# A change to a kernel

A Trainium2 kernel in Tile for eight cores. Each change is traced through the code before it is run; then its result is given, and at the end why.

## The inputs

From the reference program:

~~~python
kernel_name = 'mk_adaln_d1_jaxref_r4_151434'
_drawn_inputs = setup_float32
def setup_float32(seed: int=0):
    np.random.seed(seed)
    _w = jnp.asarray
    def _L0_attn_setup():
        import jax, jax.numpy as jnp
        import numpy as np
        import math
        B, S, DIM, HEADS = (2, 512, 256, 16)
        def _alibi_slopes(n_heads):
            def pow2_slopes(n):
                start = 2 ** (-2 ** (-(math.log2(n) - 3)))
                return [start * start ** i for i in range(n)]
            if math.log2(n_heads).is_integer():
                slopes = pow2_slopes(n_heads)
            else:
                closest = 2 ** math.floor(math.log2(n_heads))
                slopes = pow2_slopes(closest)
                slopes += pow2_slopes(2 * closest)[0::2][:n_heads - closest]
            return np.asarray(slopes, dtype=np.float32).reshape(n_heads, 1, 1)
        key = jax.random.key(0)
        k1, k2, k3 = jax.random.split(key, 3)
        x = jax.random.normal(k1, (B, S, DIM), dtype=jnp.float32)
        W_qkv = jax.random.normal(k2, (3 * DIM, DIM), dtype=jnp.float32) * 0.02
        W_o = jax.random.normal(k3, (DIM, DIM), dtype=jnp.float32) * 0.02
        return {'x': x, 'W_qkv': W_qkv, 'W_o': W_o}
    _L0_attn_in = _L0_attn_setup()
    def _L0_ffn_setup():
        import jax, jax.numpy as jnp
        import numpy as np
        D_MODEL = 256
        D_HIDDEN = 1024
        N_EXPERTS = 8
        B, S = (2, 512)
        key = jax.random.key(0)
        ks = jax.random.split(key, 4)
        sd = 1.0 / np.sqrt(D_MODEL)
        sh = 1.0 / np.sqrt(D_HIDDEN)
        return {'x': jax.random.normal(ks[0], (B, S, D_MODEL), dtype=jnp.float32), 'Wg': jax.random.normal(ks[1], (D_MODEL, N_EXPERTS), dtype=jnp.float32) * sd, 'bg': jnp.zeros((N_EXPERTS,), dtype=jnp.float32), 'W1': jax.random.normal(ks[2], (N_EXPERTS, D_MODEL, D_HIDDEN), dtype=jnp.float32) * sd, 'b1': jnp.zeros((N_EXPERTS, D_HIDDEN), dtype=jnp.float32), 'W2': jax.random.normal(ks[3], (N_EXPERTS, D_HIDDEN, D_MODEL), dtype=jnp.float32) * sh, 'b2': jnp.zeros((N_EXPERTS, D_MODEL), dtype=jnp.float32)}
    _L0_ffn_in = _L0_ffn_setup()
    _L0_c = _w((lambda *s: np.random.randn(*s).astype(np.float32) * 0.05)(2, 256))
    _L0_wmod = _w((lambda *s: np.random.randn(*s).astype(np.float32) * 0.05)(256, 6 * 256) * 256 ** (-0.5))
    _d = {'L0_attn_x': _L0_attn_in['x'], 'L0_attn_W_qkv': _L0_attn_in['W_qkv'], 'L0_attn_W_o': _L0_attn_in['W_o'], 'L0_ffn_Wg': _L0_ffn_in['Wg'], 'L0_ffn_bg': _L0_ffn_in['bg'], 'L0_ffn_W1': _L0_ffn_in['W1'], 'L0_ffn_b1': _L0_ffn_in['b1'], 'L0_ffn_W2': _L0_ffn_in['W2'], 'L0_ffn_b2': _L0_ffn_in['b2'], 'L0_c': _L0_c, 'L0_wmod': _L0_wmod}
    _x0 = _d['L0_attn_x']
    _d['L0_attn_x'] = jax.random.normal(jax.random.fold_in(jax.random.key(0), 1), (2, 2048, 256), dtype=_x0.dtype)
    del _x0
    return _d
def setup_float32(seed=0):
    import zlib
    import numpy as np
    out = dict(_drawn_inputs(seed))
    spreads = {'L0_ffn_bg': (0.0, 0.1), 'L0_ffn_b1': (0.0, 0.465), 'L0_ffn_b2': (0.0, 0.321)}
    factors = {'L0_attn_W_qkv': 3.097, 'L0_attn_W_o': 3.676}
    for name, (base, spread) in spreads.items():
        noise = np.random.default_rng([zlib.crc32(name.encode()), seed]).standard_normal(out[name].shape)
        drawn = base * np.exp(spread * noise) if base else spread * noise
        out[name] = jnp.asarray(drawn.astype(out[name].dtype))
    for name, factor in factors.items():
        out[name] = (out[name] * factor).astype(out[name].dtype)
    return out
def setup_inputs():
    return {k: jnp.asarray(v).astype(jnp.bfloat16) for k, v in setup_float32(0).items()}
~~~

## The kernel

This version passes the check below. Parts that the changes do not touch are left out, as marked.

~~~python
import numpy as np
import ml_dtypes
import concourse.bass as bass
from concourse import mybir
BF = mybir.dt.bfloat16
F32 = mybir.dt.float32
AF = mybir.ActivationFunctionType
OP = mybir.AluOpType
AX = mybir.AxisListType
ET = mybir.EngineType
NPBF = ml_dtypes.bfloat16
B, S, D, H, HD = 2, 2048, 256, 16, 16
E, HID = 8, 1024
CAP = 128
EPS = 1e-5
SLOPES = [2.0 ** (-0.5 * (h + 1)) for h in range(H)]
NB = [1, 1, 2, 2, 3, 4, 6, 8, 16, 16, 16, 16, 16, 16, 16, 16]
def input_shard_spec():
    return {
        "L0_attn_x": ("core_a", None, None),
        "L0_c": ("core_a", None),
    }
def head_units(nb):
    groups = [(j,) for j in range(8)] + [(8, 9), (10, 11), (12, 13, 14, 15)]
    units = []
    for grp in groups:
        unit, o = [], 0
        for j in grp:
            if j < nb:
                unit.append((j, o, 512 - 32 * j))
                o += 512 - 32 * j
        if unit:
            units.append(unit)
    return units
def rounds_of(t):
    banks = [(t, g, u) for g in range(4) for u in head_units(NB[4 * t + g])]
    banks.sort(key=lambda z: (z[2][0][0], z[1]))
    return [banks[i:i + 2] for i in range(0, len(banks), 2)]
def consts(nc):
    c = {}
# ... lines 41 to 43 left out
    c["slots"] = np.tile(np.concatenate([2.0 ** e * (128 + np.arange(CAP)) for e in range(E)]), (128, 1))
    c["pow2"] = np.tile(2.0 ** np.arange(E), (128, 1))
    c["ramp"] = np.tile(np.arange(8, 0, -1, dtype=np.float32), (128, 1))
# ... lines 47 to 57 left out
    c["eye32"] = np.tile(np.eye(32, dtype=np.float32), (4, 1))
# ... lines 59 to 63 left out
    big = np.concatenate([c[n] for n in order], 1).astype(NPBF)
    p = np.arange(128)[None, :]
    i = np.arange(128)[:, None] % 32
    mask = np.stack([np.where(p > 4 * i + r, -30000.0, 0.0) for r in range(4)]).astype(np.float32)
    colv = np.zeros((128, 1), np.float32)
# ... lines 69 to 79 left out
    f = np.concatenate([np.eye(128, dtype=np.float32), colv, lim, mk, mq], 1)
    k = np.arange(512)[None, :]
    maskx = np.stack([np.where(k > 4 * pos[:, None] + r, -1e30, 0.0) for r in range(4)]).astype(np.float32)
    return (nc.inline_tensor(maskx.astype(NPBF), "cmaskx"), nc.inline_tensor(big, "cbig"), offs, nc.inline_tensor(bias.astype(NPBF), "cbias"),
            nc.inline_tensor(mask.astype(NPBF), "cmask"), nc.inline_tensor(f, "cf32"))
def kernel(tc, ins, outs):
# ... lines 86 to 91 left out
    with tc.sbuf_pool(name="w", bufs=1) as wp, tc.sbuf_pool(name="tmp", bufs=3) as tp, \
            tc.sbuf_pool(name="pp", bufs=6) as pp, tc.psum_pool(name="ps", bufs=1) as ps, \
            tc.tile_pool(name="dr", bufs=1, space=bass.MemoryType.DRAM) as dr:
        def sb(shape, dt, name, tag=None):
            return wp.tile(shape, dt, name=name, tag=tag or name)
        def big():
            return ps.tile([128, 2, 512], F32, name="S", tag="S", bufs=3)
        def bigb():
            return ps.tile([128, 2, 512], BF, name="Sb", tag="S", bufs=3)
        def small():
            return ps.tile([128, 512], F32, name="O", tag="O", bufs=1)
        def accum():
            return ps.tile([128, 512], F32, name="A", tag="A", bufs=1)
# ... lines 105 to 121 left out
        KT = [sb([128, S], BF, f"KT{t}") for t in range(4)]
        KW = [128 * max(NB[4 * t:4 * t + 4]) for t in range(4)]
        for t in range(4):
            (nc.vector if t < 2 else nc.gpsimd).memset(KT[t][:, 0:KW[t]], 0.0)
        xv = x[0].rearrange("(t p r) d -> p t r d", r=4, p=128)
        xkv = x[0].rearrange("(t p) d -> p t d", p=128)
# ... lines 128 to 153 left out
        def cst(n):
            o, w = offs[n]
            return cbig[:, o:o + w]
        ident, tri, ones, slots = cst("ident"), cst("tri"), cst("ones"), cst("slots")
# ... lines 158 to 166 left out
        QT = [sb([128, 512], BF, f"QT{t}") for t in range(4)]
        Va = sb([128, 4, 4, H, 32], BF, "Va")
        V = [Va[:, c] for c in range(4)]
# ... lines 170 to 180 left out
        woT = sb([128, 4, D + 3 * E], BF, "woT")
        w3 = sb([128, 2, 3, E], BF, "w3")
        w2f = sb([128, 4, E], F32, "w2f")
        xqT = sb([128, 2, 512], BF, "xqT")
        wk8 = sb([128, 2, 128], BF, "wk8")
        cs = sb([128, E], F32, "cs")
        nm = sb([128, 160], F32, "nm")
        wgf = sb([128, 2, E], F32, "wgf")
        wgm = sb([128, 2, E], F32, "wgm")
        sb3 = sb([128, 2, 3], BF, "sb3")
        sbB = sb([128, 2, 3, 128], BF, "sbB")
        lgb = sb([128, E], F32, "lgb")
        b1T = sb([128, 64], F32, "b1T")
        def mod_cols(lo, hi):
            pm = small()
            for n in range(lo, hi):
                for k in range(2):
                    nc.tensor.matmul(pm[:, 3 * n:3 * n + 3], wm[:, k, 128 * n:128 * n + 128], sparts[:, k, :],
                                     start=(k == 0), stop=(k == 1))
            nc.vector.tensor_reduce(modT[:, lo:hi], pm[:, 3 * lo:3 * hi].rearrange("p (n t) -> p n t", t=3), AX.X, OP.add)
        def gate(dst, src, shape, nm):
            sg = tp.tile(shape, F32, name="sg" + nm, tag="yt" if nm == "b" else "sga", bufs=2)
            nc.vector.tensor_scalar(sg[:], src, 0.0, 2.0, OP.is_ge, OP.mult)
            ab = tp.tile(shape, F32, name="ab" + nm, tag="yt" if nm == "b" else "aba", bufs=2)
            cp = tp.tile(shape, F32, name="cp" + nm, bufs=1)
            nc.vector.tensor_copy(cp[:], src)
            nc.vector.scalar_tensor_tensor(ab[:], cp[:], -1.0, cp[:], OP.mult, OP.max)
            nc.vector.tensor_scalar(ab[:], ab[:], 0.25, None, OP.max)
            nc.vector.scalar_tensor_tensor(dst, sg[:], -1.0, ab[:], OP.add, OP.mult)
        def ln_stats(src, nt, nm):
            st = tp.tile([128, nt, 6], F32, name="st" + nm)
            mv = tp.tile([128, nt, 2], F32, name="mv" + nm)
            for t in range(nt):
                nc.vector.bn_stats(st[:, t, :], src[:, t, :])
            for t in range(nt):
                nc.vector.bn_aggr(mv[:, t, :], st[:, t, :])
            return mv, nt, nm
        def ln_rs(mv, nt, nm):
            ve = tp.tile([128, nt], F32, name="ve" + nm)
            nc.vector.tensor_scalar(ve[:], mv[:, :, 1], EPS, None, OP.add)
            rs = tp.tile([128, nt], F32, name="rs" + nm)
            nc.gpsimd.tensor_tensor(rs[:], ve[:], negh[:, 0:nt], OP.pow)
            return mv, rs, nt, nm
        def ln_nb(mv, rs, nt, nm):
            nb_ = tp.tile([128, nt], F32, name="nb" + nm)
            nc.vector.scalar_tensor_tensor(nb_[:], mv[:, :, 0], -1.0, rs[:], OP.mult, OP.mult)
            return rs, nb_
        def ln_fin(*a):
            return ln_nb(*ln_rs(*a))
        def ln_norm(src, rs, nb_, engs):
            xn = tp.tile([128, 4, D], BF, name="xn", bufs=3)
            for t in range(4):
                engs[t].tensor_scalar(xn[:, t, :], src[:, t, :], rs[:, t:t + 1], nb_[:, t:t + 1], OP.mult, OP.add)
            return xn
        def ln_T(xn, dst, pts=None):
            if pts is None:
                pt = ps.tile([128, 2, 512], BF, name="pt", tag="O", bufs=1)
                halves = [pt[:, 0, :], pt[:, 1, :]]
            else:
                halves = [p[:] for p in pts]
            for dh in range(2):
                for t in range(4):
                    nc.tensor.transpose(halves[dh][:, 128 * t:128 * t + 128], xn[:, t, 128 * dh:128 * dh + 128], ident)
            for dh in range(2):
                if pts is not None and dh == 0:
                    nc.scalar.activation(dst[:, dh, :], halves[dh], AF.Identity, bias=modT[:, dh:dh + 1], scale=modT[:, 2 + dh:3 + dh])
                else:
                    nc.vector.tensor_scalar(dst[:, dh, :], halves[dh], modT[:, 2 + dh:3 + dh], modT[:, dh:dh + 1], OP.mult, OP.add)
        def q_proj(t, pq=None, act=False):
            pq = pq or small()[:]
            for dh in range(2):
                nc.tensor.matmul(pq, wqkT[:, dh, t, :], hTq[:, dh, :], start=(dh == 0), stop=(dh == 1))
            if act:
                nc.scalar.activation(QT[t][:], pq, AF.Identity, bias=colv, scale=HD ** -0.5)
            else:
                nc.vector.tensor_scalar(QT[t][:], pq, HD ** -0.5, colv, OP.mult, OP.add)
        def k_proj(t, c, pk=None, full=False):
            w = 512 if full else min(512, KW[t] - 512 * c)
            if w <= 0:
                return
            pk = pk or small()[:]
            for dh in range(2):
                nc.tensor.matmul(pk[:, 0:w], wqkT[:, dh, 4 + t, :], hT[c][:, dh, 0:w], start=(dh == 0), stop=(dh == 1))
            cs = slice(512 * c, 512 * c + w)
            nc.vector.tensor_tensor(KT[t][:, cs], pk[:, 0:w], KT[t][:, cs], OP.add)
        def v_proj(c, half):
            pv = small()
            for uu in range(2):
                u = 2 * half + uu
                for dh in range(2):
                    nc.tensor.matmul(pv[:, 256 * uu:256 * uu + 256], hT[c][:, dh, 128 * u:128 * u + 128],
                                     wvT[:, dh, :], start=(dh == 0), stop=(dh == 1))
            nc.vector.tensor_copy(V[c][:, 2 * half:2 * half + 2, :, 0:16].rearrange("p u h c -> p (u h) c"),
                                  pv[:].rearrange("p (h c) -> p h c", c=16))
# ... lines 275 to 278 left out
        rmax, rmin = sb([128, 4], F32, "rmax"), sb([128, 4], F32, "rmin")
        due, step = [[] for _ in range(80)], [0]
        seen = {(t, g): 0 for t in range(4) for g in range(4)}
        def qk(n):
            rd = rounds[n]
            S_[n] = sp = big()
            for i in range(4):
                for a, (t, g, u) in enumerate(rd):
                    if i < len(u):
                        j, o, w = u[i]
                        nc.tensor.matmul(sp[:, a, o:o + w], KT[t][32 * g:32 * g + 32, 128 * j:128 * j + 128],
                                         QT[t][32 * g:32 * g + 32, 32 * j:512], start=True, stop=False)
                for a, (t, g, u) in enumerate(rd):
                    if i < len(u):
                        o = u[i][1]
                        nc.tensor.matmul(sp[:, a, o:o + 32], maskt[32 * g:32 * g + 32, :], eye32[32 * g:32 * g + 32, :],
                                         start=False, stop=True)
            P_[n] = P = pp.tile([128, 2, 512], BF, name="P")
            fill = [u[-1][1] + u[-1][2] for _, _, u in rd]
            if len(rd) == 2 and fill[0] == fill[1]:
                nc.scalar.activation(P[:, :, 0:fill[0]], sp[:, :, 0:fill[0]], AF.Exp)
            else:
                for a, f in enumerate(fill):
                    nc.scalar.activation(P[:, a, 0:f], sp[:, a, 0:f], AF.Exp)
        def pv(ns):
            todo = []
            for i in range(4):
                for n in ns:
                    for a, (t, g, u) in enumerate(rounds[n]):
                        if i < len(u):
                            todo.append((n, a, t, g, u[i]))
            todo.sort(key=lambda z: z[2])
            for n, a, t, g, (j, o, w) in todo:
                if t not in acc_:
                    acc_[t] = accum()
                seen[t, g] += 1
                left[t] -= 1
                nc.tensor.matmul(acc_[t][32 * g:32 * g + 32, 32 * j:512], V[j // 4][:, j % 4, 4 * t + g, :],
                                 P_[n][:, a, o:o + w], start=(j == 0), stop=(seen[t, g] == NB[4 * t + g]),
                                 tile_position=(0, 32 * g), skip_group_check=True)
                if t == 3:
                    leftq[j // 4] -= 1
                    if leftq[j // 4] == 0:
                        quarter(j // 4)
                elif left[t] == 0:
                    src = sb([128, 512], F32, f"accs{t}", f"xk{t}")
                    nc.vector.tensor_copy(src[:], acc_[t][:])
                    norm_start(t, src)
        def norm_start(t, src):
            da = dr.tile([4, 512], F32, name=f"da{t}")
            cd = sb([128, 16], F32, f"cd{t}")
            nc.sync.dma_start(out=da[:], in_=src[:].rearrange("(g c) q -> g c q", c=32)[:, 16, :])
            nc.sync.dma_start(out=cd[:], in_=da[:].rearrange("g (a k) -> (g a) k", k=16))
            due[max(step[0] + 3, 16 + 2 * t)].append(lambda: norm_mid(t, src, cd))
        def norm_mid(t, src, cd):
            nc.vector.reciprocal(cd[:], cd[:])
            nc.vector.tensor_reduce(rmax[:, t:t + 1], cd[:], AX.X, OP.max)
            nc.vector.tensor_reduce(rmin[:, t:t + 1], cd[:], AX.X, OP.min)
            db = dr.tile([4, 512], F32, name=f"db{t}")
            bd = tp.tile([128, 512], F32, name="bd", bufs=1)
            nc.sync.dma_start(out=db[:].rearrange("g (a k) -> (g a) k", k=16), in_=cd[:])
            for g in range(4):
                nc.sync.dma_start(out=bd[32 * g:32 * g + 32, :], in_=db[g:g + 1, :].to_broadcast([32, 512]))
            due[step[0] + 2].append(lambda: nc.gpsimd.tensor_tensor(OnT[:, t, :], src[:], bd[:], OP.mult))
        def quarter(q):
            cs = slice(128 * q, 128 * q + 128)
            if q == 0:
                den_[3] = sb([128, 512], F32, "den3", "xk3")
            dq = den_[3][:, cs]
            aq = tp.tile([128, 128], F32, name="aq", bufs=2)
            nc.vector.tensor_copy(aq[:], acc_[3][:, cs])
            def rest():
                nc.vector.stream_shuffle(dq, aq[:], [16] * 32)
                nc.vector.reciprocal(dq, dq)
                nc.vector.tensor_tensor(OnT[:, 3, cs], aq[:], dq, OP.mult)
            norms.append(rest)
            if q < 2:
                due[step[0] + 1].append(lambda: route_a(q, small()))
                due[step[0] + 2].append(lambda: run(route_b(q, nc.gpsimd)))
                due[step[0] + 3].append(lambda: route_c(q, small()))
        def prep_ga():
            mod_cols(4, 6)
            gate(gaT[:], modT[:, 4:6], [128, 2], "a")
            for n in range(2):
                nc.vector.tensor_scalar(wop[:, n, :, :, 0:16].rearrange("p t g c -> p (t g) c"),
                                        won[:, n, :].rearrange("p (h c) -> p h c", c=16), gaT[:, n:n + 1], None, OP.mult)
        def prep_wo(half):
            pwo = ps.tile([128, 512], BF, name="pwo", tag="O", bufs=1)
            for tt in range(2):
                for n in range(2):
                    nc.tensor.transpose(pwo[:, 256 * tt + 128 * n:256 * tt + 128 * n + 128],
                                        wop[:, n, 2 * half + tt].rearrange("p g c -> p (g c)"), ident)
            nc.vector.tensor_copy(woT[:, 2 * half:2 * half + 2, 0:D], pwo[:].rearrange("p (t n) -> p t n", n=D))
        def prep_b():
            mod_cols(6, 10)
            nc.vector.tensor_scalar(modT[:, 8:10], modT[:, 8:10], 1.0, None, OP.add)
            nc.gpsimd.tensor_copy(wgf[:], wg[:])
            for k in range(2):
                nc.gpsimd.tensor_scalar(wgm[:, k, :], wgf[:, k, :], cbT[:, k:k + 1], None, OP.mult)
            split3([w3[:, :, i, :] for i in range(3)], wgm[:], [128, 2, E], "w")
            split3([sb3[:, :, i] for i in range(3)], sbT, [128, 2], "s")
            nc.gpsimd.tensor_copy(sbB[:], sb3[:].unsqueeze(3).to_broadcast([128, 2, 3, 128]))
        def split3(parts, src, shape, nm_):
            rest = tp.tile(shape, F32, name="sp" + nm_, bufs=1)
            nc.gpsimd.tensor_copy(parts[0], src)
            nc.gpsimd.tensor_tensor(rest[:], src, parts[0], OP.subtract)
            nc.gpsimd.tensor_copy(parts[1], rest[:])
            nc.gpsimd.tensor_tensor(rest[:], rest[:], parts[1], OP.subtract)
            nc.gpsimd.tensor_copy(parts[2], rest[:])
        def prep_lgb():
            plb = small()
            for k in range(2):
                for i in range(3):
                    nc.tensor.matmul(plb[:, 0:E], sbB[:, k, i, :], wg[:, k, :], start=(k + i == 0), stop=False)
            nc.tensor.matmul(plb[:, 0:E], ones[0:1, :], bgr[:], start=False, stop=True)
            for k in range(2):
                nc.tensor.matmul(plb[:, E:4 * E], ones, w3[:, k].rearrange("p i e -> p (i e)"), start=(k == 0), stop=(k == 1))
            nc.vector.tensor_copy(lgb[:], plb[:, 0:E])
            nc.vector.tensor_reduce(cs[:], plb[:, E:4 * E].rearrange("p (i e) -> p e i", e=E), AX.X, OP.add)
        def prep_w2():
            pw2_ = small()
            for t in range(4):
                for n in range(2):
                    nc.tensor.matmul(pw2_[:, 24 * t:24 * t + 24], wop[:, n, t].rearrange("p g c -> p (g c)"),
                                     w3[:, n].rearrange("p i e -> p (i e)"), start=(n == 0), stop=(n == 1))
            nc.vector.tensor_reduce(w2f[:], pw2_[:, 0:96].rearrange("p (t i e) -> p t e i", t=4, e=E), AX.X, OP.add)
            split3([woT[:, :, D + E * i:D + E * i + E] for i in range(3)], w2f[:], [128, 4, E], "o")
        def prep_xqT():
            px = ps.tile([128, 2, 512], BF, name="px", tag="O", bufs=1)
            for n in range(2):
                for u in range(4):
                    nc.tensor.transpose(px[:, n, 128 * u:128 * u + 128], xq[:, u, 128 * n:128 * n + 128], ident)
            nc.vector.tensor_copy(xqT[:], px[:])
        def prep_sq(t):
            sqs[t] = tp.tile([128, 512], BF, name="sq", bufs=2)
            nc.gpsimd.tensor_tensor(sqs[t][:], QT[t][:], QT[t][:], OP.mult)
        def prep_b1():
            pb1 = ps.tile([128, 64], BF, name="pb1", tag="O", bufs=1)
            nc.tensor.transpose(pb1[:], b1n[:], ident[0:64, 0:64])
            nc.vector.tensor_copy(b1T[:], pb1[:])
        def prep_gb():
            pgb = small()
            for k in range(2):
                for q in range(3):
                    nc.tensor.matmul(pgb[:, 0:256], spb[:, k, q, :], wm[:, k, 1280:1536], start=(k + q == 0), stop=(k + q == 3))
            gate(gb[:], pgb[:, 0:256], [128, D], "b")
        xn, st_, sqs = {}, {}, {}
        def task_T(c):
            return lambda: ln_T(xn[c], hT[c])
        def task_k(t, c):
            return lambda: k_proj(t, c)
        def task_v(c):
            return lambda: (v_proj(c, 0), v_proj(c, 1))
        def task_s(c):
            def run():
                mv = ln_stats(xk[c], 4, "k")
                xn[c] = ln_rs(*mv)
            return run
        def task_sh(c, half):
            def run():
                if half == 0:
                    st_[c] = (tp.tile([128, 4, 6], F32, name="stk"), tp.tile([128, 4, 2], F32, name="mvk"))
                st, mv = st_[c]
                for t in (2 * half, 2 * half + 1):
                    nc.vector.bn_stats(st[:, t, :], xk[c][:, t, :])
                for t in (2 * half, 2 * half + 1):
                    nc.vector.bn_aggr(mv[:, t, :], st[:, t, :])
                if half:
                    xn[c] = ln_rs(mv, 4, "k")
            return run
        def task_n(c):
            def run():
                mv, rs, _, _ = xn[c]
                mr = tp.tile([128, 4], F32, name="mr")
                nc.gpsimd.tensor_scalar(mr[:], mv[:, :, 0], -1.0, None, OP.mult)
                nc.gpsimd.tensor_tensor(mr[:], mr[:], rs[:], OP.mult)
                xn[c] = tp.tile([128, 4, D], BF, name="xn", bufs=3)
                for t in range(4):
                    nc.gpsimd.tensor_scalar(xn[c][:, t, :], xk[c][:, t, :], rs[:, t:t + 1], mr[:, t:t + 1], OP.mult, OP.add)
            return run
        def v(c, h):
            return lambda: v_proj(c, h)
        def q(t):
            return lambda: q_proj(t)
        k = task_k
        steps = [[q(2)], [k(2, 0), task_sh(2, 0)], [task_T(1), task_sh(2, 1), task_n(2)], [k(1, 1)], [v(1, 0), task_sh(3, 0)],
                 [v(1, 1), task_sh(3, 1), task_n(3)], [k(2, 1)], [q(3)], [k(3, 0)], [task_T(2)], [k(2, 2), prep_ga], [v(2, 0), prep_xqT],
                 [task_T(3), lambda: prep_wo(0)], [k(2, 3), prep_b], [v(2, 1), lambda: prep_wo(1)], [v(3, 0), prep_w2], [v(3, 1), prep_lgb],
                 [k(3, 1)], [lambda: prep_sq(0)], [k(3, 2), lambda: prep_sq(1)], [], [k(3, 3)]]
        lim = cf[:, 129:145]
        x1 = sb([128, 4, D], F32, "x1")
        xn2b = sb([128, 4, D], BF, "xn2b")
        lgr = sb([128, 4, E], F32, "lgr")
        oh = sb([128, 4, E], F32, "oh")
        ohb = sb([128, 4, E], BF, "ohb")
        ohp = sb([128, 4, E], F32, "ohp")
        posm = sb([128, 4, E], F32, "posm")
        code = sb([128, 4], F32, "code")
        Pd = {}
        PT = [sb([128, E, 128], BF, f"PT{u}", f"xk{u}") for u in range(4)]
        ln2 = {}
        def route_a(u, pa, on=None):
            on, us = on or OnT, slice(128 * u, 128 * u + 128)
            for t in range(4):
                nc.tensor.matmul(pa[:, 0:D + 24], on[:, t, us], woT[:, t, :], start=(t == 0), stop=False)
            for n in range(2):
                nc.tensor.matmul(pa[:, D:D + 24], xqT[:, n, us], w3[:, n].rearrange("p i e -> p (i e)"), start=False, stop=(n == 1))
            nc.vector.tensor_tensor(x1[:, u, :], pa[:, 0:D], xq[:, u, :], OP.add)
            nc.vector.tensor_reduce(lgr[:, u, :], pa[:, D:D + 24].rearrange("p (i e) -> p e i", e=E), AX.X, OP.add)
            ln2[u] = ln_rs(*ln_stats(x1[:, u:u + 1, :], 1, "2"))
        def run(*gens):
            gens = list(gens)
            while gens:
                gens = [g for g in gens if next(g, gens) is not gens]
        def route_b(u, eng):
            rs, nb_ = ln_nb(*ln2[u])
            yield
            if eng is nc.scalar:
                nc.scalar.activation(xn2b[:, u, :], x1[:, u, :], AF.Identity, bias=nb_[:], scale=rs[:])
            else:
                eng.tensor_scalar(xn2b[:, u, :], x1[:, u, :], rs[:], nb_[:], OP.mult, OP.add)
            cl = tp.tile([128, E], F32, name="cl", bufs=2)
            nc.vector.scalar_tensor_tensor(cl[:], cs[:], nb_[:], lgb[:], OP.mult, OP.add)
            yield
            nc.vector.scalar_tensor_tensor(lgr[:, u, :], lgr[:, u, :], rs[:], cl[:], OP.mult, OP.add)
            yield
            mx = tp.tile([128, 2], F32, name="mx", bufs=2)
            nc.vector.tensor_reduce(mx[:, 0:1], lgr[:, u, :], AX.X, OP.max)
            yield
            nc.vector.scalar_tensor_tensor(oh[:, u, :], lgr[:, u, :], mx[:, 0:1], ramp, OP.is_equal, OP.mult)
            yield
            nc.vector.tensor_reduce(mx[:, 1:2], oh[:, u, :], AX.X, OP.max)
            yield
            nc.vector.tensor_scalar(ohb[:, u, :], oh[:, u, :], mx[:, 1:2], None, OP.is_equal)
            yield
            nc.vector.scalar_tensor_tensor(ohp[:, u, :], oh[:, u, :], mx[:, 1:2], pow2, OP.is_equal, OP.mult)
            yield
        def route_c(u, pp_):
            for v_ in range(u + 1):
                nc.tensor.matmul(pp_[:, 0:E], tri if v_ == u else ones, ohb[:, v_, :], start=(v_ == 0), stop=(v_ == u))
            ct = tp.tile([128, E], F32, name="ct", bufs=2)
            nc.vector.scalar_tensor_tensor(ct[:], pp_[:, 0:E], 127.0, ohp[:, u, :], OP.add, OP.mult)
            nc.vector.tensor_reduce(code[:, u:u + 1], ct[:], AX.X, OP.add)
            flat = KT[u // 2][:, E * CAP * (u % 2):E * CAP * (u % 2 + 1)]
            Pd[u] = flat.rearrange("p (e s) -> p e s", s=CAP)
            nc.vector.tensor_scalar(flat, slots, code[:, u:u + 1], None, OP.is_equal)
            nc.vector.tensor_tensor(posm[:, u, :], pp_[:, 0:E], ohb[:, u, :], OP.mult)
        def undispatch(u, ppt):
            for e in range(E):
                nc.tensor.transpose(ppt[:, e, :], Pd[u][:, e, :], ident)
            nc.scalar.copy(PT[u][:], ppt[:])
        dummy = sb([1, 1], F32, "dummy")
        warm = sb([128, 512], BF, "warm", "OnT")
        with tc.manual_schedule(engines={ET.PE, ET.Activation, ET.DVE, ET.Pool}):
            nc.vector.memset(dummy[:], 0.0)
            nc.vector.memset(warm[:], 0.0)
            nc.scalar.activation(dummy[:], dummy[:], AF.Exp)
# ... lines 536 to 545 left out
            nc.scalar.copy(sparts[:, :, 2], sil[:])
            nc.gpsimd.memset(negh[:], -0.5)
            nc.gpsimd.memset(wqkT[:], 0.0)
            for c in range(2):
                nc.gpsimd.memset(V[c][:, :, :, 16:32], 1.0)
            pwarm = small()
            def warmup(n):
                for _ in range(n):
                    nc.tensor.matmul(pwarm[:], warm[:, 0:128], warm[:], start=True, stop=True)
            def bank(tag):
                return ps.tile([128, 512], BF, name="pb" + tag, tag=tag, bufs=3 if tag == "S" else 1)
            def bankf():
                return ps.tile([128, 512], F32, name="pfS", tag="S", bufs=3)
# ... lines 559 to 573 left out
                for k in range(2):
                    nc.tensor.matmul(pm0[:, 3 * n:3 * n + 3], wm[:, k, 128 * n:128 * n + 128], sparts[:, k, :],
                                     start=(k == 0), stop=(k == 1))
            xn[0] = ln_norm(xk[0], *ln_nb(*ln0), [nc.vector] * 4)
            nc.vector.tensor_reduce(modT[:, 0:4], pm0[:, 0:12].rearrange("p (n t) -> p n t", t=3), AX.X, OP.add)
            nc.vector.tensor_scalar(modT[:, 2:4], modT[:, 2:4], 1.0, None, OP.add)
            warmup(4)
            ln_T(xn[0], hT[0], [bank("S"), bank("O")])
            nc.scalar.copy(wvT[:], pw2[:, :, 0:256])
            xnq = ln_norm(xq, *ln_nb(*lnq), [nc.vector, nc.vector, nc.gpsimd, nc.vector])
            k_proj(0, 0, bankf()[:])
            ln_T(xnq, hTq, [bank("A"), bank("S")])
            q_proj(0, bankf()[:], True)
            k_proj(1, 0)
            q_proj(1, accum()[:], True)
            qk(0)
            qk(1)
            xn[1] = ln_rs(*ln_stats(xk[1], 4, "k"))
            v_proj(0, 0)
            task_n(1)()
            v_proj(0, 1)
            for c in range(2, 4):
                nc.gpsimd.memset(V[c][:, :, :, 16:32], 1.0)
            nc.gpsimd.memset(wop[:], 0.0)
            nc.gpsimd.tensor_copy(wk8[:].rearrange("p h (x c) -> p h x c", c=16),
                                  wqkT[:, :, 4:6, :].rearrange("p h t (g c) -> p h (t g) c", c=32)[:, :, :, 0:16])
            nc.gpsimd.tensor_copy(spb[:], sparts[:].unsqueeze(3).to_broadcast([128, 2, 3, 128]))
            N = len(rounds)
            for m in range(0, N + 1, 2):
                step[0] = m // 2
                for n in (m + 2, m + 3):
                    if n < N:
                        qk(n)
                pv([n for n in (m - 1, m) if 0 <= n < N])
                if m // 2 < len(steps):
                    for f in steps[m // 2]:
                        f()
                while norms:
                    norms.pop(0)()
                for f in due[m // 2]:
                    f()
                due[m // 2] = []
            for i, fs in enumerate(due):
                step[0] = i
                for f in fs:
                    f()
            xs = [sb([128, E * CAP], BF, "xs0", "hTq"), sb([128, E * CAP], BF, "xs1", "wqn")]
            sqk = {}
            def key_norms(c):
                for dh in range(2):
                    nc.tensor.matmul(pk[:, c % 2, :], wk8[:, dh, :], hT[c][:, dh, :], start=(dh == 0), stop=(dh == 1))
                sqk[c] = pp.tile([128, 512], BF, name="sqk", tag="P")
                nc.scalar.activation(sqk[c][:], pk[:, c % 2, :], AF.Square)
            def gather_x(u):
                for dh in range(2):
                    for half in range(2):
                        nc.tensor.matmul(pd[dh][:, half, :], xn2b[:, u, 128 * dh:128 * dh + 128],
                                         Pd[u][:, 4 * half:4 * half + 4, :].rearrange("p e s -> p (e s)"), start=(u == 0), stop=(u == 3))
            pd = [big(), big()]
            pk = big()
            route_a(2, small())
            key_norms(0)
            key_norms(1)
            gather_x(0)
            route_a(3, accum())
            gather_x(1)
            run(route_b(2, nc.scalar), route_b(3, nc.scalar))
            key_norms(2)
            key_norms(3)
            route_c(2, small())
            gather_x(2)
            route_c(3, accum())
            gather_x(3)
            nc.vector.tensor_reduce(rmax[:, 3:4], den_[3][:], AX.X, OP.max)
            nc.vector.tensor_reduce(rmin[:, 3:4], den_[3][:], AX.X, OP.min)
            prep_b1()
            for half in range(2):
                hs = slice(512 * half, 512 * half + 512)
                nc.vector.tensor_scalar(xs[0][:, hs], pd[0][:, half, :], cbT[:, 0:1], sbT[:, 0:1], OP.mult, OP.add)
                nc.scalar.activation(xs[1][:, hs], pd[1][:, half, :], AF.Identity, bias=sbT[:, 1:2], scale=cbT[:, 1:2])
        flips = [0]
        order = list("OA")
        def flip(shape=(128, 512), dt=F32):
            flips[0] += 1
            n = order[flips[0] % len(order)]
            return ps.tile(list(shape), dt, name=n + "f", tag=n, bufs=3 if n == "S" else 1)
        def verdict():
            st3 = sb([128, 3], F32, "st3")
            nc.vector.tensor_reduce(st3[:, 0:1], rmax[:], AX.X, OP.max)
            nc.vector.tensor_reduce(st3[:, 1:2], rmin[:], AX.X, OP.min)
            nc.vector.tensor_scalar(st3[:, 1:2], st3[:, 1:2], -1.0, None, OP.mult)
            nc.vector.tensor_reduce(st3[:, 2:3], posm[:].rearrange("p u e -> p (u e)"), AX.X, OP.max)
            pck = big()
            nc.tensor.matmul(pck[0:16, 0, 0:128], n16[:], identf, start=True, stop=True)
            for i in range(3):
                nc.tensor.matmul(pck[0:1, 1, 128 * i:128 * i + 128], st3[:, i:i + 1], identf, start=True, stop=True)
            mx16 = sb([16, 1], F32, "mx16")
            nc.vector.tensor_reduce(mx16[:], pck[0:16, 0, 0:128], AX.X, OP.max)
            vals = sb([1, 4], F32, "vals")
            nc.vector.tensor_reduce(vals[:, 0:3], pck[0:1, 1, 0:384].rearrange("p (i q) -> p i q", q=128), AX.X, OP.max)
            pck2 = flip()
            nc.tensor.matmul(pck2[0:1, 0:16], mx16[:], identf[0:16, 0:16], start=True, stop=True)
            ub = sb([1, 24], F32, "ub")
            nc.vector.tensor_copy(ub[:, 0:16], pck2[0:1, 0:16])
            nc.vector.tensor_tensor(ub[:, 0:8], ub[:, 0:8], ub[:, 8:16], OP.mult)
            half_ = sb([1, 8], F32, "half_")
            nc.gpsimd.memset(half_[:], 0.5)
            nc.gpsimd.tensor_tensor(ub[:, 16:24], ub[:, 0:8], half_[:], OP.pow)
            nc.vector.tensor_tensor(ub[:, 16:24], ub[:, 16:24], lim[0:1, 0:8], OP.add)
            gmax = sb([1, 2], F32, "gmax")
            nc.vector.tensor_reduce(gmax[:, 0:1], ub[:, 16:24], AX.X, OP.max)
            nc.vector.tensor_scalar(gmax[:, 0:1], gmax[:, 0:1], 80.0, None, OP.min)
            eul = sb([1, 1], F32, "eul")
            nc.gpsimd.memset(eul[:], float(np.e))
            nc.gpsimd.tensor_tensor(gmax[:, 1:2], eul[:], gmax[:, 0:1], OP.pow)
            nc.vector.tensor_tensor(vals[:, 3:4], gmax[:, 1:2], vals[:, 0:1], OP.mult)
            nc.vector.tensor_tensor(vals[:], vals[:], lim[0:1, 8:12], OP.is_gt)
            flag = sb([1, 1], mybir.dt.int32, "flag")
            nc.vector.tensor_reduce(gmax[:, 0:1], vals[:], AX.X, OP.max)
            nc.vector.tensor_copy(flag[:], gmax[:, 0:1])
            return flag
        n16 = sb([128, 16], F32, "n16")
        def norms_max():
            pn = flip()
            for c in range(4):
                for u in range(4):
                    nc.tensor.matmul(pn[:, 32 * c + 8 * u:32 * c + 8 * u + 8], sqk[c][:, 128 * u:128 * u + 128], blk8, start=True, stop=True)
            for t in range(2):
                for u in range(4):
                    o = 128 + 8 * u + 4 * t
                    nc.tensor.matmul(pn[:, o:o + 4], sqs[t][:, 128 * u:128 * u + 128], blk, start=True, stop=True)
            nc.vector.tensor_tensor(nm[:], pn[:, 0:160], cf[:, 145:305], OP.mult)
            nc.vector.tensor_reduce(n16[:, 0:8], nm[:, 0:128].rearrange("p (j h) -> p h j", h=8), AX.X, OP.max)
            nc.vector.tensor_reduce(n16[:, 8:16], nm[:, 128:160].rearrange("p (u h) -> p h u", h=8), AX.X, OP.max)
        ys = sb([128, E, D], BF, "ys", "OnT")
        for e in range(E):
# ... lines 710 to 714 left out
            hb = tp.tile([128, 8, CAP], F32, name="hb", bufs=2)
            nc.vector.tensor_tensor(hb[:], ph[:].rearrange("p a (c s) -> p (a c) s", s=CAP),
                                    b1T[:, 8 * e:8 * e + 8].unsqueeze(2).to_broadcast([128, 8, CAP]), OP.add)
            gl = tp.tile([128, 8, CAP], BF, name="gl", bufs=2)
# ... lines 719 to 734 left out
        def exact():
            mf = tp.tile([128, 512], BF, name="sq", bufs=2)
# ... lines 737 to 743 left out
            onx = tp.tile([128, 4, 512], BF, name="onx", tag="hb", bufs=2)
            for u in range(4):
                ot = pp.tile([128, H, 32], BF, name="ot", tag="P")
                po = ps.tile([128, H, 32], F32, name="po", tag="A", bufs=1)
                for h in range(H):
# ... lines 749 to 751 left out
                    mc = tp.tile([128, 3], F32, name="mc", bufs=2)
                    ng = tp.tile([128, 1], F32, name="ng", bufs=2)
# ... lines 754 to 757 left out
                    for b_, w in enumerate(wid):
                        nc.vector.tensor_reduce(mc[:, b_:b_ + 1], banks[b_][:, 0:w, :].rearrange("p a n -> p (a n)"), AX.X, OP.max)
                    if len(wid) == 2:
                        nc.vector.tensor_reduce(mc[:, 2:3], mc[:, 0:2], AX.X, OP.max)
                    top = 2 if len(wid) == 2 else 0
                    nc.gpsimd.tensor_scalar(ng[:], mc[:, top:top + 1], -1.0, None, OP.mult)
                    for b_, w in enumerate(wid):
                        pe = pp.tile([128, 2, 512], BF, name="pe", tag="P")
                        nc.scalar.activation(pe[:, 0:w, :], banks[b_][:, 0:w, :], AF.Exp, bias=ng[:])
                        pt = ps.tile([128, 8, 128], BF, name="ptx", tag="O", bufs=1)
                        for jj in range(4 * w):
                            nc.tensor.transpose(pt[:, jj, :], pe[:, jj // 4, 128 * (jj % 4):128 * (jj % 4) + 128], ident)
                        ptb = pp.tile([128, 8, 128], BF, name="ptb", tag="P")
# ... lines 771 to 774 left out
                rd = tp.tile([128, H], F32, name="rd", bufs=2)
                nc.vector.reciprocal(rd[:], po[:, :, 16])
                nc.vector.tensor_tensor(ot[:], po[:], rd[:].unsqueeze(2).to_broadcast([128, H, 32]), OP.mult)
                for t in range(4):
                    pt = ps.tile([128, 4, 128], BF, name="ptx", tag="O", bufs=1)
                    nc.tensor.transpose(pt[:, 0, :], ot[:, 4 * t:4 * t + 4, :].rearrange("p g c -> p (g c)"), ident)
                    nc.vector.tensor_copy(onx[:, t, 128 * u:128 * u + 128], pt[:, 0, :])
            for u in range(4):
                route_a(u, flip(), onx)
                run(route_b(u, nc.vector))
            hx = pp.tile([128, 2, 512], BF, name="hx", tag="P")
            for dh in range(2):
                pt = ps.tile([128, 4, 128], BF, name="ptx", tag="O", bufs=1)
# ... lines 788 to 791 left out
            acc = tp.tile([128, 4, D], F32, name="accx", tag="hb", bufs=2)
            nc.vector.memset(acc[:], 0.0)
            for e in range(E):
# ... lines 795 to 800 left out
                for u in range(4):
# ... lines 802 to 804 left out
                    yb = tp.tile([128, D], F32, name="yt", bufs=2)
# ... lines 806 to 816 left out
        for u in range(4):
# ... lines 818 to 820 left out
            yt = tp.tile([128, D], F32, name="yt", bufs=2)
# ... lines 822 to 824 left out
        with tc.collective(replica_groups=[list(range(8))], shared_outs=[e[:] for e in every], sems=4) as col:
            def send(u):
                return col.remote_dma_broadcast_einops(every[u][:], fin[:, u, :], remote_sem=col.sems[u], repeat="R p d -> S p R d")
            inc = [send(0), send(1)]
            for u in range(4):
                col.wait_inc(col.sems[u], inc[u], acquire=[every[u][:]])
                if u < 2:
                    inc.append(send(u + 2))
        for u in range(4):
            for b_ in range(2):
# ... lines 835 to 837 left out
~~~

## The check

Each version is built for the chip and then run in the instruction-level simulator with its race detector on. The run must end, and the outputs must be finite and agree with the reference within bounds. A version can fail by a data race, a semaphore race, a deadlock, NaN or inf, wrong values, a read of memory that it has not written, or a refusal by the build. The simulator fills memory that was never written with NaN and refuses most reads of bytes that still belong to an earlier tile. Tile gives a tile its slot at its first write; tiles of one tag take their slots in the order in which the code first writes them, while other ready work may be reordered; a deadlock over slots is found when the kernel is built. The race detector takes semaphore waits and drains, with what follows from them, as order. Queue order serves between TensorE's matmuls and transposes, except in the row-tile case below; on another engine it does not order a compute instruction's write after an earlier compute instruction's read, whatever the distance. It also counts as data races, when nothing orders them, two engines on one PSUM bank and 32-partition quadrant, reads included; two matmuls from different row tiles of one tiling mode into one bank and quadrant; and two Pool instructions in which different Q7 cores both read or both write the same 16 partitions, the cores being counted from each operand's start partition. A wait on an engine's compute instruction covers its earlier compute instructions. Most reads of SBUF or PSUM bytes last written under another tensor's name are refused, padding included.

## Change 1, to the kernel above

~~~diff
--- before.py
+++ after.py
@@ -329,7 +329,7 @@
             cd = sb([128, 16], F32, f"cd{t}")
             nc.sync.dma_start(out=da[:], in_=src[:].rearrange("(g c) q -> g c q", c=32)[:, 16, :])
             nc.sync.dma_start(out=cd[:], in_=da[:].rearrange("g (a k) -> (g a) k", k=16))
-            due[max(step[0] + 3, 16 + 2 * t)].append(lambda: norm_mid(t, src, cd))
+            due[max(step[0] + 2, 16 + 2 * t)].append(lambda: norm_mid(t, src, cd))
         def norm_mid(t, src, cd):
             nc.vector.reciprocal(cd[:], cd[:])
             nc.vector.tensor_reduce(rmax[:, t:t + 1], cd[:], AX.X, OP.max)
@@ -352,10 +352,13 @@
                 nc.vector.reciprocal(dq, dq)
                 nc.vector.tensor_tensor(OnT[:, 3, cs], aq[:], dq, OP.mult)
             norms.append(rest)
-            if q < 2:
-                due[step[0] + 1].append(lambda: route_a(q, small()))
-                due[step[0] + 2].append(lambda: run(route_b(q, nc.gpsimd)))
-                due[step[0] + 3].append(lambda: route_c(q, small()))
+            if q == 0:
+                chain = route_b(0, nc.gpsimd)
+                due[step[0] + 2].append(lambda: route_a(0, small()))
+                for later in (4, 5, 6):
+                    due[step[0] + later].append(lambda: [next(chain, None) for _ in range(3)])
+            if q == 1:
+                due[step[0] + 2].append(lambda: route_a(1, small()))
         def prep_ga():
             mod_cols(4, 6)
             gate(gaT[:], modT[:, 4:6], [128, 2], "a")
@@ -463,8 +466,8 @@
         k = task_k
         steps = [[q(2)], [k(2, 0), task_sh(2, 0)], [task_T(1), task_sh(2, 1), task_n(2)], [k(1, 1)], [v(1, 0), task_sh(3, 0)],
                  [v(1, 1), task_sh(3, 1), task_n(3)], [k(2, 1)], [q(3)], [k(3, 0)], [task_T(2)], [k(2, 2), prep_ga], [v(2, 0), prep_xqT],
-                 [task_T(3), lambda: prep_wo(0)], [k(2, 3), prep_b], [v(2, 1), lambda: prep_wo(1)], [v(3, 0), prep_w2], [v(3, 1), prep_lgb],
-                 [k(3, 1)], [lambda: prep_sq(0)], [k(3, 2), lambda: prep_sq(1)], [], [k(3, 3)]]
+                 [task_T(3), lambda: prep_wo(0)], [k(2, 3), prep_b], [v(2, 1)], [v(3, 0), lambda: prep_wo(1)], [v(3, 1)],
+                 [k(3, 1), prep_w2], [prep_lgb], [k(3, 2), lambda: prep_sq(0)], [prep_b1, lambda: prep_sq(1)], [k(3, 3)]]
         lim = cf[:, 129:145]
         x1 = sb([128, 4, D], F32, "x1")
         xn2b = sb([128, 4, D], BF, "xn2b")
@@ -601,13 +604,16 @@
             N = len(rounds)
             for m in range(0, N + 1, 2):
                 step[0] = m // 2
-                for n in (m + 2, m + 3):
-                    if n < N:
-                        qk(n)
+                todo = steps[m // 2] if m // 2 < len(steps) else []
+                if m + 2 < N:
+                    qk(m + 2)
+                for f in todo[1:]:
+                    f()
+                if m + 3 < N:
+                    qk(m + 3)
                 pv([n for n in (m - 1, m) if 0 <= n < N])
-                if m // 2 < len(steps):
-                    for f in steps[m // 2]:
-                        f()
+                for f in todo[:1]:
+                    f()
                 while norms:
                     norms.pop(0)()
                 for f in due[m // 2]:
@@ -634,19 +640,20 @@
             route_a(2, small())
             key_norms(0)
             key_norms(1)
+            route_c(0, small())
             gather_x(0)
             route_a(3, accum())
-            gather_x(1)
-            run(route_b(2, nc.scalar), route_b(3, nc.scalar))
             key_norms(2)
             key_norms(3)
+            run(route_b(3, nc.scalar), route_b(2, nc.scalar), route_b(1, nc.gpsimd))
+            route_c(1, small())
+            gather_x(1)
             route_c(2, small())
             gather_x(2)
             route_c(3, accum())
             gather_x(3)
             nc.vector.tensor_reduce(rmax[:, 3:4], den_[3][:], AX.X, OP.max)
             nc.vector.tensor_reduce(rmin[:, 3:4], den_[3][:], AX.X, OP.min)
-            prep_b1()
             for half in range(2):
                 hs = slice(512 * half, 512 * half + 512)
                 nc.vector.tensor_scalar(xs[0][:, hs], pd[0][:, half, :], cbT[:, 0:1], sbT[:, 0:1], OP.mult, OP.add)
~~~

### Trace

1. The hunks, in order.
 - `norm_start`: the `norm_mid` slot uses `step[0] + 2` instead of `+ 3`. Touches `bd` (tp, bufs=1), `cd`, `due`.
 - `quarter`: q=0 now queues `route_a(0)` at +2 and three thirds of one `route_b(0)` generator at +4, +5, +6. q=1 queues only `route_a(1)`. `route_c(0)`, `route_c(1)` and `route_b(1)` leave the loop.
 - `steps`: `prep_wo(1)`, `prep_w2`, `prep_lgb`, `prep_sq` and `prep_b1` move. Touches PSUM tag O, `woT`, `lgb`, `cs`, `sq`.
 - Main loop: `todo[1:]` now runs between `qk(m + 2)` and `qk(m + 3)`, and `todo[:1]` after `pv`.
 - Tail: `route_c(0)` and `route_c(1)` are added. `run` now takes three `route_b` generators (u = 3, 2, 1). The gathers are reordered and `prep_b1` is removed. Touches tags `cl`, `mx`, `nb2`, `rs2`, `mv2`, `ct`, O, A.

2. Round numbers. The line that builds `rounds` is left out; t = 0, 1, 2, 3 in order is taken here. `rounds_of` gives 3, 11, 22 and 22 rounds, so N = 58 and the steps run 0 to 29. At t=0 `left` reaches zero with round 2 (step 1), at t=1 with round 13 (step 7), and at t=2 with round 35 (m=36, step 18).

3. Does the earlier `norm_mid` upset `bd`? For t=0 it is due at 16 and its multiply at 18. For t=1 these are 18 and 20. For t=2, `max(18 + 2, 20)` = 20 and then 22. At step 20 `norm_mid(2)` stands in the list before the multiply of t=1, so the DMA into the new `bd` comes before the last read of the old one. That DMA goes out by `nc.sync`, and SP is not in `engines={ET.PE, ET.Activation, ET.DVE, ET.Pool}`. The Pool multiply needs only the old `bd`, so the DMA waits for it and there is no cycle. The `OnT` part for t=2 is written at step 22.

4. Quarter 0 ends with round 43 (pv at m=44, step 22). `route_a(0)` runs at 24, after the multiply of step 22 and after `rest`, which `norms.pop(0)()` issues in step 22. `woT` is complete by then: `prep_wo(1)` at 15 and `prep_w2` at 17, with `w3` from `prep_b` at 13. `lgb` and `cs` come from `prep_lgb` at 18 and are first read at 26. These reads follow their writers.

5. Does the split generator finish? `route_b` has eight yields. Three times three `next` calls reach the end on the ninth, so `ohb[:, 0, :]` and `ohp[:, 0, :]` are issued by step 28. `chain` is local to that call of `quarter`, so the lambdas hold the right generator. Quarter 1 ends with round 51 (step 26), so `route_a(1)` is at 28 and sets `ln2[1]` before the tail.

6. Loop reordering. The first trip issues `qk(2)`, `qk(3)`, `pv([0])`, then `q(2)`. A middle trip, step 12, issues `qk(26)`, `prep_wo(0)`, `qk(27)`, the pv, then `task_T(3)`. The O tile of `prep_wo` is read by DVE in the line after its transposes, so O returns before the next user. `task_n(2)` now precedes `task_T(1)`: of the three `xn` buffers it takes that of `xn[0]`, whose transposes were issued before the loop. At the last trip, m=58, no `qk` remains and pv(57) runs. Nothing here waits on later work.

7. Tail operands. `route_c(0)` writes `Pd[0]` into `KT[0]` before `gather_x(0)`, and `route_c(1)` stands before `gather_x(1)`. `route_c(1)` reads `ohb` of 0 and 1, both issued. `b1T` is written at step 20. These orders hold.

8. Three generators in one `run`: do the buffers suffice? `run` advances each generator by one yield per pass: `gens = [g for g in gens if next(g, gens) is not gens]`. A yield gives None, so all three stay in the list and move in lockstep.
 - Pass 1: `ln_nb` for u=3, 2, 1. `nb2` has the pool's default three buffers, enough for three tiles.
 - Pass 2: each generator creates `cl = tp.tile([128, E], F32, name="cl", bufs=2)` and writes it with `nc.vector.scalar_tensor_tensor(cl[:], ...)`.
 - Pass 3: each reads its `cl` in the `lgr` operation, also on `nc.vector`.

9. Slots of `cl` by hand. The tile of u=0 was last read in the third `next` at step 26, so both slots can be free. In pass 2, `cl` of u=3 takes one and that of u=2 takes the other. The write of `cl` for u=1 needs a third. A slot comes back only when the last accessor of `cl` of u=3 is done, which is `nc.vector.scalar_tensor_tensor(lgr[:, u, :], lgr[:, u, :], rs[:], cl[:], ...)` in pass 3.

10. Could that read go first? Both instructions are on DVE. The tail is indented inside `with tc.manual_schedule(engines={... ET.DVE ...})`, which by its name and its list takes DVE's order from the code. In that order the u=1 `cl` write stands before the u=3 `lgr` operation. So DVE stands at a write that waits for a slot, and the only release is an instruction behind it on DVE's own queue. The Trainium skill calls the VectorE queue strict FIFO, so the chip would not pull the later read ahead either. The cycle closes. The version before ran two generators here, and two fit `bufs=2`.

11. The same count hits `mx`, also `bufs=2`: written in pass 4 by `tensor_reduce(mx[:, 0:1], ...)` and read until `ohp` in pass 8. Three live tiles again meet two slots, later in the queue. `rs2` and `mv2` have three buffers: with u=0 read out by step 26, u = 1, 2 and 3 fit.

12. Remaining places. Tag A in the tail is used by `route_a(3, accum())` and `route_c(3, accum())`, each read by DVE before the next use. `pd` and `pk` fill the three S slots as before. Pool's `eng.tensor_scalar` for u=1 reads `x1` in SBUF, which is legal for Pool.

13. Weighing. The loop, the norms and the split chain close by program order and counts. The fault met first is the third `cl` in the three-way `run`: three tiles live in two slots with the release behind the waiter on DVE. It is certain if `manual_schedule` keeps the written order, and the build's search for deadlocks over slots would find it. Only a scheduler free to lift the `lgr` read ahead would escape. The forecast is a deadlock.

Verdict before the run: it deadlocks (chance of passing: 6 in 100).

### Result

The version deadlocked.

~~~text
concourse.bass_interp.DeadlockException: Deadlock detected!
Tile every0_5360 (needed by I-5365, InstRemoteDMABroadcastHostgenTriggerAnt from kernel.py::832) is waiting for a slot of tag 'KT0' of pool 'w' (bufs=1); all of that tag's slots are held by KT0_128.
Tile every1_5361 (needed by I-5365, InstRemoteDMABroadcastHostgenTriggerAnt from kernel.py::832) is waiting for a slot of tag 'KT1' of pool 'w' (bufs=1); all of that tag's slots are held by KT1_129.
Tile every2_5362 (needed by I-5365, InstRemoteDMABroadcastHostgenTriggerAnt from kernel.py::832) is waiting for a slot of tag 'KT2' of pool 'w' (bufs=1); all of that tag's slots are held by KT2_130.
Tile every3_5363 (needed by I-5365, InstRemoteDMABroadcastHostgenTriggerAnt from kernel.py::832) is waiting for a slot of tag 'KT3' of pool 'w' (bufs=1); all of that tag's slots are held by KT3_131.
Tile cl_1520 (needed by I-1521, InstTensorScalarPtr from kernel.py::504) is waiting for a slot of tag 'cl' (without tag= or offset=, a tile's tag is its name) of pool 'tmp' (bufs=2); all of that tag's slots are held by cl_1514, cl_1517.
If the tiles on a line above must be live at the same time, raise bufs= for their tag or give some of them another tag.
Core 0, ins I-1522, InstTensorScalarPtr from kernel.py::506 deadlocked waiting for instruction I-1521, InstTensorScalarPtr from kernel.py::504 to start in instruction I-1522
Core 0, ins I-1523, InstTensorScalarPtr from kernel.py::506 deadlocked waiting for instruction I-1522, InstTensorScalarPtr from kernel.py::506 to start in instruction I-1523
Core 0, ins I-1524, InstTensorScalarPtr from kernel.py::506 deadlocked waiting for instruction I-1521, InstTensorScalarPtr from kernel.py::504 to complete in instruction I-1524
Core 0, ins I-1524, InstTensorScalarPtr from kernel.py::506 deadlocked waiting for instruction I-1523, InstTensorScalarPtr from kernel.py::506 to start in instruction I-1524
[cut]
~~~

## Trying a fix

Steps 9 and 10 found it: cl_1520, needed by I-1521 (line 504), waits on cl_1514 and cl_1517, while I-1522 (line 506) waits for I-1521 to start. Step 11 names the same slip in `mx`. Keeping the three-way `run` needs three slots in each tag.

~~~diff
--- before.py
+++ after.py
@@ -501,10 +501,10 @@
             else:
                 eng.tensor_scalar(xn2b[:, u, :], x1[:, u, :], rs[:], nb_[:], OP.mult, OP.add)
-            cl = tp.tile([128, E], F32, name="cl", bufs=2)
+            cl = tp.tile([128, E], F32, name="cl", bufs=3)
             nc.vector.scalar_tensor_tensor(cl[:], cs[:], nb_[:], lgb[:], OP.mult, OP.add)
             yield
             nc.vector.scalar_tensor_tensor(lgr[:, u, :], lgr[:, u, :], rs[:], cl[:], OP.mult, OP.add)
             yield
-            mx = tp.tile([128, 2], F32, name="mx", bufs=2)
+            mx = tp.tile([128, 2], F32, name="mx", bufs=3)
             nc.vector.tensor_reduce(mx[:, 0:1], lgr[:, u, :], AX.X, OP.max)
             yield
~~~

With three slots each, the tiles of u=3, 2 and 1 fit together; those of u=0 are read out before the tail. `rs2`, `mv2` and `nb2` already have three. The data cost 32 plus 8 bytes per partition before padding, a small risk for a space total that is not printed. A fault behind the first could still show in the reordered tail, but its operands and PSUM slots count out, so a pass is likely. Chance of passing: 88 in 100.

The patched version passed the check.

The pass confirms that three slots each for `cl` and `mx` suffice for the three-way `run`, and the check found no other fault behind the first; the patched version was not run on a chip. The patch cures the fault and adds no order. It gives up only a little SBUF and no part of the change. The `mx` hunk was not tested alone, so the run does not prove its need. Running u=1 in a separate `run` would be another place, at the cost of the lockstep.

## Why change 1 failed

A tile holds its slot until its last access, and a tag has `bufs` slots. The rule comes from the code and the message. Where `manual_schedule` fixes DVE's order, a write may not wait for a slot that only a later DVE instruction frees. Before the change the same `bufs=2` lines were safe, because at most two `route_b` generators ran in lockstep.

On a chip. The build stops while the instructions are being ordered, so no program exists and nothing reaches a chip.

The trace in hindsight. Steps 8 to 10 decided it, and they hold. Step 10 took the fixed DVE order from the name and engine list of `manual_schedule`; the message's chain of starts bears it out.

Step 11's second shortage recounts correctly: three `mx` tiles are live in two slots. The failing build stopped before it, and the patched version has three slots there, so no run shows it alone.

Step 2 rested on a left-out line for the order of `rounds`, which the verdict does not need. Step 3's conclusion about `bd` agrees with the pass of the patched version, which keeps the earlier `norm_mid`.

To carry over. When a change adds a generator to a lockstep `run` under a manual schedule, count, pass by pass, the live tiles of every tag against `bufs`. Where the reads come a pass later on the same engine, one tile too many is a deadlock.
